# A change to a kernel

A Trainium2 kernel in raw Bass. Each change is traced through the code before it is run; then its result is given, and at the end why.

## The inputs

From the reference program:

~~~python
kernel_name = 'mk_gps_d1_gnn_r8_bf3e38'
~~~

The reference program's inputs, by name, type and shape:

~~~text
x: float32 [1250, 768]
src: int32 [21250]
dst: int32 [21250]
L0_gnn_norm_g: float32 [768]
L0_gnn_norm_b: float32 [768]
L0_gnn_W1: float32 [768, 768]
L0_gnn_a_src1: float32 [4, 192]
L0_gnn_a_dst1: float32 [4, 192]
L0_gnn_b1: float32 [768]
L0_gnn_W2: float32 [768, 192]
L0_gnn_a_src2: float32 [2, 96]
L0_gnn_a_dst2: float32 [2, 96]
L0_gnn_b2: float32 [192]
L0_gnn_Wu: float32 [960, 768]
L0_gnn_bu: float32 [768]
L0_mix_qkv_w: float32 [768, 2304]
L0_mix_qkv_b: float32 [2304]
L0_mix_proj_w: float32 [768, 768]
L0_mix_proj_b: float32 [768]
L0_mix_fc1_w: float32 [768, 3072]
L0_mix_fc1_b: float32 [3072]
L0_mix_fc2_w: float32 [3072, 768]
L0_mix_fc2_b: float32 [768]
L0_mix_ln1_w: float32 [768]
L0_mix_ln1_b: float32 [768]
L0_mix_ln2_w: float32 [768]
L0_mix_ln2_b: float32 [768]
L0_ffn_router_w: float32 [4, 768]
L0_ffn_router_b: float32 [4]
L0_ffn_w1: float32 [4, 768, 1536]
L0_ffn_b1: float32 [4, 1536]
L0_ffn_w2: float32 [4, 1536, 768]
L0_ffn_b2: float32 [4, 768]
L0_ffn_ln_g: float32 [768]
L0_ffn_ln_b: float32 [768]
~~~

## The kernel

This version passes the check below. Parts that the changes do not touch are left out, as marked.

~~~python
from contextlib import ExitStack
import concourse.bass as bass
from concourse import mybir
N = 1250
D = 768
TP = 125
NT = N // TP
CH = 418
NCH = 3
NS = CH * NCH
CHUNKS = ((0, 418), (418, 416), (834, 416))
P = 128
KT = D // P
# ... lines 14 to 21 left out
NEG = 0.2
HD = 64
NHEAD = D // HD
EXP, TOPK = 4, 2
GK = 4
# ... lines 27 to 41 left out
        self.eng, self.sem, self.n = eng, sem, 0
    def link(self, ins):
        ins.then_inc(self.sem, 1)
        self.n = self.n + 1
        self.eng.wait_ge(self.sem, self.n)
# ... lines 47 to 57 left out
PG_WU, PG_W1, PG_W2, PG_WB, PG_KV, PG_Q, PG_PJ, PG_MLP = 0, 6, 12, 14, 16, 28, 34, 40
NRAW = 3
# ... lines 60 to 67 left out
def page_landed(i):
    return 16 * sum(page_loads(p) for p in range(i % NRAW, i + 1, NRAW))
# ... lines 70 to 84 left out
    last = (t + 1) * TP - 1
    return max(c for c, (a, n) in enumerate(CHUNKS) if a <= last)
XFIRST = 3
def x_tiles(t):
    return (t - XFIRST,) if t >= XFIRST else ()
def ln_tiles(t):
    return {1: (0, 1, 2, 3), 2: (4, 5, 6, 7), 3: (8, 9)}.get(t, ())
# ... lines 92 to 98 left out
def gps_layer(nc, A, out):
    ctx = ExitStack()
    with ctx:
# ... lines 102 to 110 left out
        follow("pe_side", ("c0_mm", KT), ("ssb_mm", NT), ("ssb2_mm", NT), ("xm_tr", NT), ("l_tr", NT), ("y_tr", NT))
# ... lines 112 to 120 left out
        def sem(name):
            name = kept.get(name, (name, 0))[0]
            if name not in sems:
                sems[name] = ctx.enter_context(nc.semaphore(name))
            return sems[name]
        def at(name, value):
            return sem(name), value + kept.get(name, (name, 0))[1]
# ... lines 128 to 135 left out
        md_d = dram("md_d", (NT, TP, N), fp32)
# ... lines 137 to 139 left out
        ones = sb("ones", [P, TP], fp32)
        ones_row = sb("ones_row", [1, P], fp32)
        tri = sb("tri", [NT, NT], fp32)
        V = sb("V", [P, NV], fp32)
# ... lines 144 to 148 left out
        S = sb("S", [TP, NT, 8], fp32)
# ... lines 150 to 161 left out
        zsel = sb("zsel", [NHEAD, KT, P], f32r)
# ... lines 163 to 165 left out
        raw = [sb(f"raw{q}", [P, D], fp32) for q in range(NRAW)]
# ... lines 167 to 186 left out
        def pages(tag, ks):
            return [(f"{tag}_{h}{k}", page, f32r) for k in ks for h in ("hi", "lo")]
        RX = area([("X_hi", [P, KT, N], f32r), ("X_lo", [P, KT, N], f32r)],
                  [(f"PT{q}", [TP, N], fp32) for q in range(2)] + [(f"md{q}", [TP, N], fp32) for q in range(2)]
                  + [("G2", [TP, NT, H2, C2 + 1], fp32), ("ssb2", [TP, H2, N], fp32), ("rr0", [TP, N], fp32), ("o1h", [P, KT, TP + 1], f32r),
                     ("o1l", [P, KT, TP + 1], f32r), ("out1_0", [TP, D], fp32), ("out1_1", [TP, D], fp32),
                     ("dg2_0", [TP, H2, TP], fp32), ("dg2_1", [TP, H2, TP], fp32), ("pr2", [TP, 4, C2], fp32)],
                  [(f"PT{q}_", [TP, N], fp32) for q in range(2)] + [(f"md{q}_", [TP, N], fp32) for q in range(2)]
                  + [("G2_", [TP, NT, H2, C2 + 1], fp32), ("ssb2_", [TP, H2, N], fp32), ("rr0_", [TP, N], fp32), ("out2_0", [TP, H2 * C2], fp32),
# ... lines 196 to 198 left out
        RT = area([("TOK", [TP, NT, D], fp32)],
# ... lines 200 to 203 left out
                  [(f"q_{h}{q}", [P, CH], f32r) for q in range(QRING) for h in ("hi", "lo")] + [("KVf", [P, KT, P + 2], fp32)],
                  [("TK", [TP, NT, D], fp32)])
        RM = area([("iota", [TP, NS], fp16), ("D1z", [TP, TP], fp16), ("identb", [TP, TP], bf16), ("Zs", [TP, 2 * CH + TP], bf16)]
# ... lines 207 to 214 left out
                  + [(f"mds{q}", [TP, N], fp32) for q in range(2)],
                  pages("w1", range(KT)), pages("kv0", range(KT)), pages("wq", range(KT)),
# ... lines 217 to 219 left out
                  [(f"h{k}{b}", [P, N], f32r) for b, k in ((0, "h"), (0, "l"), (1, "h"), (1, "l"), (2, "h"), (2, "l"), (3, "h"))])
        RW = area(pages("wu", range(KT)),
                  [(f"sm{q}", [TP, N], fp32) for q in range(3)] + [("ssb", [TP, H1, N], fp32)],
                  pages("kv1", range(KT)), pages("wp", range(KT)),
                  [("hl3", [P, N], f32r)] + pages("dw", range(GK)) + [(f"b2r{e}", [TP, D], fp32) for e in range(TOPK)])
        RE = area([("bbc", [P, KT, TP], fp32), ("c0", [TP, D], fp32), ("a1", [TP, 2, D], fp32), ("bu", [TP, D], fp32),
                   ("xu0", [TP, D], fp32), ("xu1", [TP, D], fp32), ("fx", [P, KT, TP], fp32)],
# ... lines 227 to 229 left out
                  + [(f"wb_{h}{k}", [C2, D], f32r) for k in range(H2) for h in ("hi", "lo")] + [("rr1", [TP, N], fp32)],
                  [(f"{k}{q}", [P, CH], fp32) for k in ("qe", "qr", "zb", "at") for q in range(2)]
                  + [("zr", [NHEAD, CH], fp32)] + [(f"z_{k}{q}", [NHEAD, CH], f32r) for q in range(2) for k in ("hi", "lo")]
                  + [ ("kd", [P, KT, NHEAD], fp32), ("kd_hi", [P, KT, NHEAD], f32r), ("kd_lo", [P, KT, NHEAD], f32r),
                     ("n_hi", [P, KT, P], f32r), ("n_lo", [P, KT, P], f32r)],
                  [(f"uw_{k}{u}", [P, KT, P], f32r) for u in range(3) for k in ("hi", "lo")]
                  + [(f"tr{q}", [P, CH], fp32) for q in range(3)] + [("m_e", [P, CH], fp32), ("m_n", [P, CH], fp32)],
                  [(f"x2s{q}", [TP, D], fp32) for q in range(3)] + [(f"ftx{q}", [P, KT, TP], fp32) for q in range(2)])
        X_hi, X_lo, TOK, G, TK = RX["X_hi"], RX["X_lo"], RT["TOK"], RT["G"], RT["TK"]
        def page_list(area_, tag, n=KT):
            return [(area_[f"{tag}_hi{k}"], area_[f"{tag}_lo{k}"]) for k in range(n)]
        wu, w1, wq, wp, dw = (page_list(*a) for a in ((RW, "wu"), (RM, "w1"), (RM, "wq"), (RW, "wp"), (RW, "dw", GK)))
# ... lines 242 to 248 left out
        X = [(X_hi[:, k, :], X_lo[:, k, :]) for k in range(KT)]
# ... lines 250 to 255 left out
        def vcol(name, k, parts=P):
            if isinstance(k, int):
                return V[0:parts, VC[name] + k:VC[name] + k + 1]
            return V[0:parts, ds(k + VC[name], 1)]
# ... lines 260 to 267 left out
        def edge_sums(t):
            return pb if t in (1, XFIRST) else pa
        def graph_slot(u):
            return wide(pa if u >= NT - XFIRST - 1 and (u - NT + XFIRST) % 2 else pb, 0)
        def columns(t):
            return slice(t * TP, (t + 1) * TP)
# ... lines 274 to 277 left out
        def _(sp):
            vst = RM["t0_0"]
            for v, name in enumerate(("src", "dst")):
# ... lines 281 to 290 left out
            def rows_page(i, W, k, c=0):
                page_load(i, (raw[i % NRAW][:], W.rearrange("(k p) n -> k p n", p=P)[k, :, c:c + D]))
            def page_load(i, *srcs):
                if i >= NRAW:
                    sp.wait_ge(*at("bw_split", i - NRAW + 1))
                for dst, src in srcs:
                    sp.dma_start(dst, src).then_inc(sem(f"bw_in{i % NRAW}"), 16)
            for n in range(3):
                for t in ln_tiles(n + 1):
                    sp.dma_start(TOK[:, t, :], x_t[t]).then_inc(sem(f"x_in{n}"), 16)
                if n == 0:
                    for k in range(3):
                        rows_page(PG_WU + k, A["gnn_Wu"][0:D, :], k)
            sp.dma_start(rb[:], A["ffn_router_b"].rearrange("(a n) -> a n", a=1)).then_inc(sem("rb_in"), 16)
            sp.dma_start(RE["bu"][:], A["gnn_bu"].partition_broadcast(TP)).then_inc(sem("bu_in"), 16)
            sp.dma_start(RE["xu1"][:], A["mix_fc2_b"].partition_broadcast(TP)).then_inc(sem("bu_in"), 16)
            sp.dma_start(RE["a1"][:, 0, :], A["gnn_a_src1"].rearrange("h c -> (h c)").partition_broadcast(TP)).then_inc(sem("a1_in"), 16)
            sp.dma_start(RE["a1"][:, 1, :], A["gnn_a_dst1"].rearrange("h c -> (h c)").partition_broadcast(TP)).then_inc(sem("a1_in"), 16)
            def graph_tile(u):
                sp.wait_ge(*at("wt_ev", u + 1))
                sp.dma_start(wt_d[u], RE[f"xu{u % 2}"][:]).then_inc(sem(f"wt_out{u % 2}"), 16)
                if u + 2 < NT:
                    sp.wait_ge(*at(f"wt_out{u % 2}", 16 * (u // 2 + 1)))
                    sp.dma_start(RE[f"xu{u % 2}"][:], x_t[u + 2]).then_inc(sem(f"xu_in{u % 2}"), 16)
            for t in range(NT):
                if t >= XFIRST + 2:
                    graph_tile(t - XFIRST - 2)
# ... lines 318 to 328 stand in the diff
                if t == 2:
                    sp.wait_ge(*at("bu_ok", 1))
                    sp.dma_start(RE["xu0"][:], x_t[0]).then_inc(sem("xu_in0"), 16)
# ... lines 332 to 340 stand in the diff
                page_load(i, (raw[i % NRAW][:, 0:n * C1].rearrange("p (k n) -> p k n", n=C1), w2s[:, 4 * k:4 * k + n, :]))
            for k in range(H2):
                i = PG_WB + k
                page_load(i, (raw[i % NRAW][0:C2, :], A["gnn_Wu"][D + k * C2:D + (k + 1) * C2, :]))
            def count_loads(L):
                t, s = L % NT, L % 2
                if L >= 2:
                    l2, p = divmod(L - 2, NT)
                    sp.wait_ge(*at("at_mn", (STEPS1 + H2 * (p + 1)) if l2 else H1 * (p + 1)))
                sp.dma_start(RX[f"md{s}"][:], md_d[t]).then_inc(sem(f"md_in{s}"), 16)
            def kv_load(g, k):
                i = kv_page(g, k)
                rows = A["mix_qkv_w"].rearrange("(k p) n -> k p n", p=P)[k]
                page_load(i, (raw[i % NRAW][:, 0:HD2], rows[:, D + g * HD2:D + (g + 1) * HD2]),
                          (raw[i % NRAW][:, HD2:D], rows[:, 2 * D + g * HD2:2 * D + (g + 1) * HD2]))
            sp.wait_ge(*at("g_mm", NT))
            for s in range(2):
                sp.wait_ge(*at(f"md_out{s}", 16 * NT // 2))
# ... lines 359 to 406 left out
            def block_page(i, src):
                page_load(i, (raw[i % NRAW][:].rearrange("p (k n) -> p k n", k=KT), src))
# ... lines 409 to 419 left out
            for k in range(GK):
                page_load(down_page(0, k), (raw[down_page(0, k) % NRAW][:], fc2[k]))
            for g in range(1, MLP_GROUPS):
                for b in range(GK):
                    block_page(up_page(g, b), fc1[:, :, (GK * g + b) * P:(GK * g + b + 1) * P])
                for k in range(GK):
                    page_load(down_page(g, k), (raw[down_page(g, k) % NRAW][:], fc2[GK * g + k]))
# ... lines 427 to 432 left out
            for e in range(TOPK):
                ei_ = sp.value_load(rti[0:1, e:e + 1], min_val=0, max_val=EXP - 1)
                for g in range(EXP_GROUPS):
                    G_ = MLP_GROUPS + EXP_GROUPS * e + g
                    for b in range(GK):
                        src = w1e[:, ds(ei_, 1), :, (GK * g + b) * P:(GK * g + b + 1) * P]
                        block_page(up_page(G_, b), src.rearrange("p e k n -> p (e k) n"))
# ... lines 440 to 446 left out
                    for k in range(GK):
                        src = w2e[:, ds(ei_, 1), GK * g + k:GK * g + k + 1, :]
                        page_load(down_page(G_, k), (raw[down_page(G_, k) % NRAW][:], src.rearrange("p e k n -> p (e k n)")))
# ... lines 450 to 462 left out
        def _(pe):
            def token_tile(slot, t, blocks, weights, pages_=None):
                cols = columns(t)
                for k, ((xh_, xl_), (wh_, wl_)) in enumerate(zip(blocks, weights)):
                    if pages_ is not None and t == 0:
                        pe.wait_ge(*at("bw_split", pages_[k] + 1))
# ... lines 469 to 473 left out
            def six_transposes(bank4, bank2, src):
                for m in range(KT):
                    last = nc.tensor.transpose(six(bank4, bank2, m), src[:, m * P:(m + 1) * P], ident[0:TP, 0:TP])
# ... lines 477 to 479 left out
            pe.wait_ge(*at("cst", 2))
# ... lines 481 to 499 left out
            def edge_counts(t):
# ... lines 501 to 503 left out
                if t == 1:
                    pe.wait_ge(*at("v_cp", 1))
                if t >= 2:
                    pe.wait_ge(*at("e_sb", t - 1 if t <= XFIRST + 1 else t))
# ... lines 508 to 521 left out
            def x_transposes(u):
                pe.wait_ge(*at("ln_xn", u + 1))
                if u:
                    pe.wait_ge(*at("x_ev", u))
                else:
                    pe.wait_ge(*at("e_sb", XFIRST + 1))
                six_transposes(pb[:, 3, :], pb[:, 2, :], TOK[:, u, :]).then_inc(sem("x_tr"), 1)
            def graph_product(u):
                pe.wait_ge(*at("x_lo", u + 1))
                if u == NT - XFIRST - 1:
                    pe.wait_ge(*at("e_sb", NT))
                if u:
                    pe.wait_ge(*at("wt_ev", u if u < NT - XFIRST - 1 else u - 1))
                token_tile(graph_slot(u), u, X, wu, [PG_WU + k for k in range(KT)]).then_inc(sem("wt_mm"), 1)
            def constant_row(k):
                i = PG_W1 + k
                pe.wait_ge(*at("bbc", 1))
                pe.wait_ge(*at(f"bw_in{i % NRAW}", page_landed(i)))
                for c in range(2):
                    last = nc.tensor.matmul(pa[0:TP, 2 + c, 0:HD2], RE["bbc"][:, k, :], raw[i % NRAW][:, c * HD2:(c + 1) * HD2],
                                            start=(k == 0), stop=(k == KT - 1))
                last.then_inc(sem("c0_mm"), 1)
            pe.wait_ge(*at("bnd", 1))
            pe.wait_ge(*at("c_const", 4))
            for t in range(NT):
                edge_counts(t)
                for u in x_tiles(t):
# ... lines 549 to 551 left out
            for u in range(NT - XFIRST, NT):
                x_transposes(u)
                if u == NT - XFIRST:
# ... lines 555 to 562 left out
            def spread(t):
# ... lines 564 to 566 left out
                nc.tensor.matmul(pa[0:TP, t % 3, 0:H1 * TP], ones[0:TP, :], RE[f"dg{t % 2}"][:].rearrange("p h n -> p (h n)"),
                                 start=True, stop=True).then_inc(sem("ssb_mm"), 1)
            pe.wait_ge(*at("x_ev", NT))
            for t in range(NT):
# ... lines 571 to 576 left out
                token_tile(wide(pb, (t + 1) % 2), t, X, w1, [PG_W1 + k for k in range(KT)]).then_inc(sem("g_mm"), 1)
# ... lines 578 to 606 left out
            def second_layer(t):
                pe.wait_ge(*at("o1_lo", t + 1))
                pe.wait_ge(*at("bw_split", PG_W2 + 2))
# ... lines 610 to 627 left out
            def out2_wu(t):
                pe.wait_ge(*at("o2_lo", t + 1))
                pe.wait_ge(*at("bw_split", PG_WB + H2))
# ... lines 631 to 685 left out
            def q_job(r):
# ... lines 687 to 690 left out
                for kk in range(KT):
                    if r == 0:
                        pe.wait_ge(*at("bw_split", PG_Q + kk + 1))
# ... lines 694 to 709 left out
            def q_apply(r):
# ... lines 711 to 719 left out
                for n, z_ in enumerate((RE[f"z_hi{c % 2}"], RE[f"z_lo{c % 2}"])):
                    last = nc.tensor.matmul(den[:, 0:w], zsel[:, m, :], z_[:, 0:w], start=(n == 0), stop=(n == 1))
# ... lines 722 to 759 left out
            for t in range(3, NT):
                project(t)
                for u in {3: (0, 1), 4: (2, 3)}.get(t, (t - 1,)):
                    tile_back(u)
            def back_to_features(src, t):
                return six_transposes(pb[:, 2 * (t % 2), :], pb[:, 2 * (t % 2) + 1, :], src)
            def up_job(group, b, c, j):
                o, n = CHUNKS[c]
                wh_, wl_ = uw[(GK * group + b) % 3]
                pe.wait_ge(*at("bw_split", up_page(group, b) + 1))
                if j >= 4:
                    pe.wait_ge(*at("up_act", j - 3))
                for kk in range(KT):
                    for q, (w_, x_) in enumerate(((wh_, X_hi), (wh_, X_lo), (wl_, X_hi))):
# ... lines 774 to 832 left out
        def _(pool):
            ch = Chain(pool, sem("pool_chain"))
            g_ = nc.gpsimd
            zf = RW["sm0"][0:NHEAD, 0:D].rearrange("p (m a n) -> p m a n", m=KT, a=2)
# ... lines 837 to 839 left out
            g_.memset(zf, 0.0)
            g_.memset(ones[:], 1.0)
# ... lines 842 to 847 left out
            g_.affine_select(out=ident[:], in_=ident[:], compare_op=ALU.not_equal, fill=1.0, base=0,
                             pattern=[[-1, P]], channel_multiplier=1).then_inc(sem("cst"), 1)
            g_.affine_select(out=tri[:], in_=tri[:], compare_op=ALU.is_ge, fill=1.0, base=0,
                             pattern=[[-1, NT]], channel_multiplier=1).then_inc(sem("cst"), 1)
# ... lines 852 to 861 left out
                g_.affine_select(out=m, in_=m, compare_op=ALU.not_equal, fill=1.0, base=0,
                                 pattern=[[-1, TP]], channel_multiplier=1).then_inc(sem("c_const"), 1)
            blocks = bdiag[:].rearrange("p (a n) -> p a n", n=HD)
            ch.link(g_.affine_select(out=blocks, in_=blocks, compare_op=ALU.is_ge, fill=0.0, base=0,
                                     pattern=[[-HD, 2], [0, HD]], channel_multiplier=1))
            g_.affine_select(out=blocks, in_=blocks, compare_op=ALU.is_ge, fill=0.0, base=HD - 1,
                             pattern=[[HD, 2], [0, HD]], channel_multiplier=-1)
            ch.link(g_.affine_select(out=kdm[:], in_=kdm[:], compare_op=ALU.is_ge, fill=0.0, base=0,
                                     pattern=[[P, KT], [-HD, NHEAD]], channel_multiplier=1))
            ch.link(g_.affine_select(out=kdm[:], in_=kdm[:], compare_op=ALU.is_ge, fill=0.0, base=HD - 1,
                                     pattern=[[-P, KT], [HD, NHEAD]], channel_multiplier=-1))
            ch.link(g_.affine_select(out=zf, in_=zf, compare_op=ALU.not_equal, fill=1.0, base=0,
                                     pattern=[[-2, KT], [-1, 2], [0, HD]], channel_multiplier=1))
            ch.link(g_.tensor_copy(zsel[:].rearrange("p m (a n) -> p m a n", a=2), zf))
            def split(i, hi, lo, src):
                pool.wait_ge(*at(f"bw_in{i % NRAW}", page_landed(i)))
                ch.link(g_.tensor_copy(hi, src))
# ... lines 879 to 915 stand in the diff
            pool.wait_ge(*at("g_mm", NT))
            g_.memset(RX["G2"][:, :, :, C2:C2 + 1], 1.0).then_inc(sem("g2_one"), 1)
            pool.wait_ge(*at("g_s", NT))
            pool.wait_ge(*at("ssb_mm", NT))
            for k in range(2):
                i, n = PG_W2 + k, (4, 2)[k]
                w = RE[f"w2c{k}"]
                split(i, w[:, :, 0:C1], w[:, :, C1:2 * C1], raw[i % NRAW][:, 0:n * C1].rearrange("p (k n) -> p k n", n=C1))
            for k in range(H2):
                i = PG_WB + k
                split(i, wbp[k][0][:], wbp[k][1][:], raw[i % NRAW][0:C2, :])
            for k in range(KT):
                split_page(kv_page(0, k), kvw[0][k])
# ... lines 929 to 932 left out
            for t in range(NT):
                xs = RT[f"xs{t % 2}"]
                pool.wait_ge(*at(f"xs_in{t % 2}", 16 * (t // 2 + 1)))
                g_.tensor_scalar(xs[:], xs[:], rs[:, 2, t:t + 1], None, ALU.mult).then_inc(sem("xs_sc"), 1)
                if t == 2:
                    pool.wait_ge(*at("at_tr", 3 * STEPS))
                if 2 <= t < 2 + KT:
                    split_page(kv_page(1, t - 2), kvw[1][t - 2])
            pool.wait_ge(*at("kv_mm", NT))
            for k in range(KT):
                split_page(PG_Q + k, wq[k])
            pool.wait_ge(*at("kvf", 2))
            KVf, kd = RT["KVf"], RE["kd"]
            for m in range(KT):
                last = g_.tensor_scalar(kd[:, m, :], kdm[:, m, :], KVf[:, m, P:P + 1], None, ALU.mult)
            ch.link(last)
            ch.link(g_.tensor_copy(RE["kd_hi"][:], kd[:]))
            g_.tensor_tensor(RE["kd_lo"][:], kd[:], RE["kd_hi"][:].bitcast(fp32), ALU.subtract)
            for m in range(KT):
                last = g_.tensor_tensor(KVf[:, m, 0:P], KVf[:, m, 0:P], bdiag[:], ALU.mult)
            ch.link(last)
            ch.link(g_.tensor_copy(RE["n_hi"][:], KVf[:, :, 0:P]))
            g_.tensor_tensor(RE["n_lo"][:], KVf[:, :, 0:P], RE["n_hi"][:].bitcast(fp32), ALU.subtract).then_inc(sem("mats"), 1)
            pool.wait_ge(*at("kv_mm", 2 * NT))
            for k in range(KT):
                split_page(PG_PJ + k, wp[k])
            def blocks_view(ap):
                return ap.rearrange("p (k n) -> p k n", k=KT)
            def up_split(group, b):
# ... lines 962 to 965 left out
                split(i, uw[u % 3][0][:], uw[u % 3][1][:], blocks_view(raw[i % NRAW][:]))
            def down_split(group, k):
                if group:
                    pool.wait_ge(*at("dn_mm", NT * group))
                split_page(down_page(group, k), dw[k])
            def tile_bias(t):
                pool.wait_ge(*at(f"l_in{t % 3}", 32 * (t // 3 + 1)))
                g_.tensor_tensor(RM[f"xn{t % 3}"][:], RM[f"xn{t % 3}"][:], RM["pb_row"][:], ALU.add).then_inc(sem("l_pre"), 1)
# ... lines 974 to 997 left out
            for t in range(NT):
                pool.wait_ge(*at(f"X2_in{t}", 16))
                g_.tensor_tensor(X2[:, t, :], X2[:, t, :], bt[:], ALU.add).then_inc(sem("f_x2"), 1)
            for t in range(NT - 1):
                pool.wait_ge(*at("f_x2", t + 1))
                pool.wait_ge(*at("f_m", t + 1))
                g_.tensor_tensor(TK[:, t, :], TK[:, t, :], X2[:, t, :], ALU.add).then_inc(sem("f_o"), 1)
        @block.scalar
        def _(act):
            A_ = nc.scalar.activation
            act.wait_ge(*at("v_tr", 1))
            A_(V[:, 0:NV1], pb[:, 0, 0:NV1], ACT.Copy)
            A_(V[:, NV1:NV1 + NV2], pb[:, 0, P:P + NV2], ACT.Copy)
            A_(V[0:C2, VC["gnn_b2"]:VC["gnn_b2"] + 2], pb[0:C2, 0, 2 * P:2 * P + 2], ACT.Copy).then_inc(sem("v_cp"), 1)
            eps = {name: V[0:TP, VC[name]:VC[name] + 1] for name in ("eps5", "eps8")}
            def x_out(u):
                act.wait_ge(*at("x_tr", u + 1))
                for n, dst in enumerate((X_hi[:, :, columns(u)], RE["fx"][:])):
                    if n and u:
                        act.wait_ge(*at("x_lo", u))
# ... lines 1018 to 1023 stand in the diff
                    a, b = tiles[0], tiles[-1] + 1
                    act.wait_ge(*at("ln_ag", b))
                    A_(ve[:, 0, a:b], mv[:, a:b, 1], ACT.Sqrt, bias=eps["eps5"]).then_inc(sem("ln_sd"), 1)
                if t == 5:
                    act.wait_ge(*at("ln_v", 1))
                    A_(ve[:, 2, :], ve[:, 1, :], ACT.Sqrt, bias=eps["eps5"])
                    A_(ve[:, 3, :], ve[:, 1, :], ACT.Sqrt, bias=eps["eps8"]).then_inc(sem("ln_sd"), 1)
                t0, mds = RM[f"t0_{t % 2}"], RM[f"mds{t % 2}"]
                act.wait_ge(*at("e_acc", t + 1))
                if t >= 2:
                    act.wait_ge(*at("e_md", t - 1))
                A_(t0[:].rearrange("p (c n) -> p c n", c=NCH), edge_sums(t)[0:TP, 0:NCH, 0:CH], ACT.Copy).then_inc(sem("e_sb"), 1)
                for u in x_tiles(t):
                    x_out(u)
                act.wait_ge(*at("e_sb", t + 1))
                if t >= 2:
                    act.wait_ge(*at(f"md_out{t % 2}", 16 * (t // 2)))
                A_(mds[:], t0[:, 0:N], ACT.Relu, scale=-BIG, bias=V[0:TP, VC["big"]:VC["big"] + 1])
                A_(t0[:, 0:N], t0[:, 0:N], ACT.Ln, bias=V[0:TP, VC["tiny"]:VC["tiny"] + 1]).then_inc(sem("e_ln"), 1)
                if tiles:
# ... lines 1044 to 1051 stand in the diff
                act.wait_ge(*at("ssb_mm", t + 1))
                A_(RW["ssb"][:, :, columns(t)], pa[0:TP, t % 3, 0:H1 * TP].rearrange("p (h n) -> p h n", h=H1), ACT.Copy,
                   scale=-NEG).then_inc(sem("ssb_ev"), 1)
            for t in range(NT):
                act.wait_ge(*at("g_s", t + 1))
                if t >= 2:
                    act.wait_ge(*at("ssb_mm", t - 1))
                for h in range(H1):
                    last = A_(RE[f"dg{t % 2}"][:, h, :], ident[0:TP, 0:TP], ACT.Identity, scale=S[:, t, h:h + 1])
                last.then_inc(sem("dg"), 1)
                if t >= 1:
# ... lines 1063 to 1067 left out
            def above(i):
# ... lines 1069 to 1071 left out
                src = RW["ssb"][:, h, :] if layer == 1 else RX["ssb2"][:, h, :]
                A_(rr[i % 2][:], src, ACT.Relu, scale=-(1 - NEG) / NEG, bias=s_dst(i)).then_inc(sem("at_r"), 1)
            def least_above(i):
                j = i % 4
                act.wait_ge(*at("at_mn", i + 1))
                A_(nb[:, 4 + j:5 + j], mx[:, j:j + 1], ACT.Relu, scale=-(1 - NEG) / NEG, bias=s_dst(i)).then_inc(sem("at_r1"), 1)
            def minus_max(i):
                j = i % 4
                act.wait_ge(*at("at_r1", i + 1))
                A_(nb[:, j:j + 1], nb[:, 4 + j:5 + j], ACT.Identity, scale=-1.0, bias=mx[:, j:j + 1]).then_inc(sem("at_nb"), 1)
            def weights(i):
# ... lines 1083 to 1085 left out
                A_(sm[i % 3][:], sm[i % 3][:], ACT.Exp, bias=nb[:, j:j + 1]).then_inc(sem("at_ex"), 1)
            def back_out(i):
# ... lines 1088 to 1090 left out
                A_(RX[f"PT{i % 2}"][:, 0:4 * TP], pa[0:TP, 0, 0:4 * TP], ACT.Copy).then_inc(sem("at_e0"), 1)
            def divided(i):
# ... lines 1093 to 1099 left out
                A_(dst, sums(i)[0:TP, 0:n], ACT.Identity, scale=rden[:, j:j + 1]).then_inc(sem("at_n"), 1)
            def out1_high(t):
# ... lines 1102 to 1104 left out
                for m in range(KT):
                    last = A_(RX["o1h"][:, m, 0:TP], six(pb[:, 2, :], pb[:, 3, :], m), ACT.Identity, bias=vcol("gnn_b1", m))
                last.then_inc(sem("o1_hi"), 1)
            def h2_out(t):
                act.wait_ge(*at("h2_mm", t + 1))
                A_(RX["G2"][:, t, :, 0:C2], pb[0:TP, 1, C1:2 * C1].rearrange("p (g n) -> p g n", g=H2), ACT.Copy).then_inc(sem("h2_lo"), 1)
            def diagonals2(t):
# ... lines 1112 to 1114 left out
                for h in range(H2):
                    last = A_(RX[f"dg2_{t % 2}"][:, h, :], ident[0:TP, 0:TP], ACT.Identity, scale=S2[:, t, h:h + 1])
                last.then_inc(sem("dg2"), 1)
            def scores2_out(t):
                act.wait_ge(*at("ssb2_mm", t + 1))
                A_(RX["ssb2"][:, :, columns(t)], pb[0:TP, 1, 0:H2 * TP].rearrange("p (h n) -> p h n", h=H2), ACT.Copy,
                   scale=-NEG).then_inc(sem("ssb2_ev"), 1)
            def out2_high(t):
# ... lines 1123 to 1125 left out
                for g in range(H2):
                    last = A_(RX["o2h"][:, g, 0:TP], pb[0:C2, 2, g * P:g * P + TP], ACT.Identity, bias=vcol("gnn_b2", g, C2))
# ... lines 1128 to 1173 left out
            def x_out(t):
                act.wait_ge(*at("xm_tr", t + 1))
                if t >= 2:
                    act.wait_ge(*at("xm_lo", t - 1))
                for m in range(KT):
                    last = A_(RT[f"ft{t % 2}"][:, m, :], six(pa[:, 1, :], pa[:, 2, :], m), ACT.Identity,
                              scale=vcol("mix_ln1_w", m), bias=vcol("mix_ln1_b", m))
                last.then_inc(sem("xm_ev"), 1)
            x_out(0)
            x_out(1)
            for n in range(2 * NT):
                kx, ke = RT[f"kx{n % 2}"], RT[f"ke{n % 2}"]
                act.wait_ge(*at("kv_ev", n + 1))
                A_(ke[:], kx[:], ACT.Exp)
                A_(kx[:], kx[:], ACT.Relu).then_inc(sem("k_act"), 1)
                if n + 2 < NT:
                    x_out(n + 2)
            def q_parts(r):
# ... lines 1192 to 1195 left out
                A_(RE[f"qe{r % 2}"][:, 0:w], pb[:, r % 2, 0:w], ACT.Exp, bias=vcol("mix_qkv_b", m))
                A_(RE[f"qr{r % 2}"][:, 0:w], pb[:, r % 2, 0:w], ACT.Relu, bias=vcol("mix_qkv_b", m)).then_inc(sem("q_e"), 1)
            def z_out(r):
# ... lines 1199 to 1202 left out
                A_(RE[f"zb{r % 2}"][:, 0:w], apply_banks(r)[1][:, 0:w], ACT.Copy).then_inc(sem("z_cp"), 1)
# ... lines 1204 to 1209 left out
            def root(tag, t, name):
                act.wait_ge(*at(f"{tag}_ag", t + 1))
                A_(ve[:, 3, t:t + 1], mv[:, t, 1:2], ACT.Sqrt, bias=eps[name]).then_inc(sem(f"{tag}_sd"), 1)
            def normal(tag, t, out_, in_):
                act.wait_ge(*at(f"{tag}_rs", t + 1))
                A_(out_, in_, ACT.Identity, scale=rs[:, 0, t:t + 1], bias=nm[:, t:t + 1]).then_inc(sem(f"{tag}_xh"), 1)
            def l_features(t):
# ... lines 1217 to 1219 left out
                for m in range(KT):
                    last = A_(RM[f"ftl{t % 2}"][:, m, :], six(*apply_banks(t), m), ACT.Identity,
                              scale=vcol("mix_ln2_w", m), bias=vcol("mix_ln2_b", m))
                last.then_inc(sem("l_ev"), 1)
            def y_features(t):
# ... lines 1225 to 1227 left out
                for m in range(KT):
                    last = A_(RE[f"ftx{t % 2}"][:, m, :], six(pb[:, 2 * (t % 2), :], pb[:, 2 * (t % 2) + 1, :], m), ACT.Copy,
                              accum_out=psums[:, t, m:m + 1])
                last.then_inc(sem("y_ev"), 1)
            for t in range(NT):
# ... lines 1233 to 1236 left out
                else:
                    for u in {3: (0, 1), 4: (2, 3)}.get(t, (t - 1,)):
# ... lines 1239 to 1243 left out
            def up(group, func, bias):
                for n, (b, c) in enumerate(up_order(group)):
# ... lines 1246 to 1250 left out
                    last = A_(RE[f"tr{j % 3}"][:, 0:w], pb[:, j % 4, 0:w], ACT.Identity if func == "mish" else func, bias=bias(b))
                    if func == "mish":
                        if j >= 1:
                            act.wait_ge(*at("h_lo", j))
                        last = A_(RE["m_e"][:, 0:w], pb[:, j % 4, 0:w], ACT.Exp, bias=bias(b))
                    last.then_inc(sem("up_act"), 1)
            for g in range(MLP_GROUPS):
                up(g, ACT.Gelu, lambda b: vcol("mix_fc1_b", GK * g + b))
# ... lines 1259 to 1265 left out
            A_(rt[0:1, 17:18], rt[0:1, 16:17], ACT.Exp).then_inc(sem("r_e"), 1)
            act.wait_ge(*at("r_idx", 1))
            for e in range(TOPK):
                er = act.value_load(rti[0:1, e:e + 1], min_val=0, max_val=EXP - 1)
                def ups(func):
                    for g in range(EXP_GROUPS):
                        up(MLP_GROUPS + EXP_GROUPS * e + g, func, lambda b: vcol("ffn_b1", er * (2 * KT) + GK * g + b))
# ... lines 1273 to 1283 left out
        def _(dve):
# ... lines 1285 to 1300 left out
            ch.link(v.scalar_tensor_tensor(out=bb[:, 1, :], in0=pb[0:NT, 2, P:P + NEP], scalar=bc[:, 6:7],
                                           in1=bb[:, 0, :], op0=ALU.is_ge, op1=ALU.mult))
            v.tensor_tensor(bb[:, 2, :], bb[:, 1, :], ix[:, 0, :], ALU.mult)
            ch.link(v.tensor_tensor(bb[:, 3, :], bb[:, 1, :], ix[:, 1, :], ALU.mult))
            v.tensor_reduce(bc[:, 4:5], bb[:, 2, :], AX.X, ALU.max)
            ch.link(v.tensor_reduce(bc[:, 3:4], bb[:, 3, :], AX.X, ALU.max))
            ch.link(v.tensor_scalar(bc[:, 5:6], bc[:, 3:4], -1.0, float(NEP), ALU.mult, ALU.add))
            ch.link(v.tensor_scalar(bc[:, 0:1], bc[:, 5:6], float(NEP - 1), None, ALU.min))
            ch.link(v.scalar_tensor_tensor(out=bc[:, 1:2], in0=bc[:, 0:1], scalar=1.0, in1=bc[:, 4:5],
                                           op0=ALU.add, op1=ALU.max))
            ch.link(v.tensor_tensor(bc[:, 3:4], bc[:, 1:2], bc[:, 0:1], ALU.subtract))
            ch.link(v.tensor_scalar(bc[:, 4:5], bc[:, 3:4], 0.5, 0.25, ALU.mult, ALU.add))
            ch.link(v.tensor_scalar(bc[:, 5:6], bc[:, 4:5], 8388608.0, None, ALU.add))
            v.tensor_scalar(bc[:, 2:3], bc[:, 5:6], -8388608.0, None, ALU.add).then_inc(sem("e_bc"), 1)
# ... lines 1315 to 1317 left out
            def one_hots(t):
# ... lines 1319 to 1321 left out
                with dve.Fori(0, loops) as p:
                    for q in range(RING):
                        first = 2 * p + p0 + q // 2
                        dve.wait_ge(*at(f"oh_used{q}", p + before + 1))
                        v.tensor_scalar(RM[f"D1h{q}"][:], RM["iota"][:, columns(t)],
# ... lines 1327 to 1336 left out
            def token_norms(t):
                tiles = ln_tiles(t)
                a, b = tiles[0], tiles[-1] + 1
                dve.wait_ge(*at("ln_ag", b))
                dve.wait_ge(*at("ln_sd", t))
                ch.link(v.reciprocal(rs[:, 0, a:b], ve[:, 0, a:b]))
                v.scalar_tensor_tensor(out=nm[:, a:b], in0=mv[:, a:b, 0], scalar=-1.0, in1=rs[:, 0, a:b],
                                       op0=ALU.mult, op1=ALU.mult).then_inc(sem("ln_rs"), 1)
            def graph_rows(u):
                xu = RE[f"xu{u % 2}"]
                dve.wait_ge(*at(f"xu_in{u % 2}", 16 * (u // 2 + 1)))
# ... lines 1348 to 1360 stand in the diff
                if t == 4:
                    ch.link(v.tensor_tensor(ve[:, 1, :], mv[:, :, 1], rs[:, 0, :], ALU.mult))
                    v.tensor_tensor(ve[:, 1, :], ve[:, 1, :], rs[:, 0, :], ALU.mult).then_inc(sem("ln_v"), 1)
# ... lines 1364 to 1373 stand in the diff
            dve.wait_ge(*at("xn_out", 16 * NT))
            for t in range(NT):
                dve.wait_ge(*at("g_mm", t + 1))
                for c in range(2):
                    last = v.scalar_tensor_tensor(out=G[:, t, 2 * c:2 * c + 2, 0:C1],
                                                  in0=pb[0:TP, 2 * ((t + 1) % 2) + c, 0:HD2].rearrange("p (h n) -> p h n", h=2), scalar=rs[:, 1, t:t + 1],
                                                  in1=RE["c0"][:, c * HD2:(c + 1) * HD2].rearrange("p (h n) -> p h n", h=2), op0=ALU.mult, op1=ALU.add)
                last.then_inc(sem("g_ev"), 1)
                if t == 0:
                    dve.wait_ge(*at("a1_in", 32))
                    for s in range(2):
                        dve.wait_ge(*at(f"wt_out{s}", 16 * NT // 2))
                dve.wait_ge(*at("g_ev", t + 1))
                for k in range(2):
                    for h in range(H1):
                        last = v.scalar_tensor_tensor(out=RE["pr"][:, 4 * k + h, :], in0=G[:, t, h, 0:C1], scalar=1.0,
                                                      in1=RE["a1"][:, k, h * C1:(h + 1) * C1], op0=ALU.mult, op1=ALU.mult,
# ... lines 1391 to 1393 left out
            v.tensor_scalar(Sp[:], S[:, :, 4:8], 1 - NEG, None, ALU.mult).then_inc(sem("sn"), 1)
            def masked(i):
# ... lines 1396 to 1401 left out
                src = RW["ssb"][:, h, :] if layer == 1 else RX["ssb2"][:, h, :]
                v.tensor_tensor_reduce(out=sm[i % 3][:], in0=src, in1=RX[f"md{L % 2}"][:], scale=1.0, scalar=3e38,
                                       op0=ALU.add, op1=ALU.min, accum_out=mx[:, i % 4:i % 4 + 1]).then_inc(sem("at_mn"), 1)
            def slopes(i):
                dve.wait_ge(*at("at_mn", i + 1))
                dve.wait_ge(*at("at_r", i + 1))
                v.scalar_tensor_tensor(out=sm[i % 3][:], in0=sm[i % 3][:], scalar=-1.0, in1=rr[i % 2][:], op0=ALU.mult, op1=ALU.add
# ... lines 1409 to 1422 left out
            def out1_low(t):
                dve.wait_ge(*at("o1_hi", t + 1))
                for m in range(KT):
                    last = v.scalar_tensor_tensor(out=RX["o1l"][:, m, 0:TP], in0=six(pb[:, 2, :], pb[:, 3, :], m), scalar=vcol("gnn_b1", m),
                                                  in1=RX["o1h"][:, m, 0:TP].bitcast(fp32), op0=ALU.add, op1=ALU.subtract)
                last.then_inc(sem("o1_lo"), 1)
            def scores2(t):
                rows = RX["G2"][:, t, :, 0:C2]
                dve.wait_ge(*at("h2_lo", t + 1))
                v.tensor_tensor(rows, pb[0:TP, 1, 0:C1].rearrange("p (g n) -> p g n", g=H2), rows, ALU.add).then_inc(sem("h2_ev"), 1)
# ... lines 1433 to 1435 left out
                for k in range(2):
                    for h in range(H2):
                        last = v.scalar_tensor_tensor(out=RX["pr2"][:, 2 * k + h, :], in0=RX["G2"][:, t, h, 0:C2], scalar=1.0,
                                                      in1=RE["a2"][:, 2 * k + h, :], op0=ALU.mult, op1=ALU.mult,
                                                      accum_out=S2[:, t, 2 * k + h:2 * k + h + 1])
                last.then_inc(sem("g2_s"), 1)
            def out2_low(t):
                dve.wait_ge(*at("o2_hi", t + 1))
                for g in range(H2):
                    last = v.scalar_tensor_tensor(out=RX["o2l"][:, g, 0:TP], in0=pb[0:C2, 2, g * P:g * P + TP], scalar=vcol("gnn_b2", g, C2),
                                                  in1=RX["o2h"][:, g, 0:TP].bitcast(fp32), op0=ALU.add, op1=ALU.subtract)
                last.then_inc(sem("o2_lo"), 1)
            def graph_out(t):
# ... lines 1449 to 1451 left out
                v.tensor_tensor(w2(xw[:]), pb[0:TP, 0:2, 0:HD2], w2(xw[:]), ALU.add).then_inc(sem("xg_ev"), 1)
# ... lines 1453 to 1468 left out
            v.tensor_scalar(S2p[:], S2[:, :, 2:4], 1 - NEG, None, ALU.mult).then_inc(sem("sn"), 1)
# ... lines 1470 to 1484 left out
            def split_tile(t, ft, ready, done):
                cols = columns(t)
                dve.wait_ge(*at(ready, t + 1))
                ch.link(v.tensor_copy(X_hi[:, :, cols], ft))
                v.tensor_tensor(X_lo[:, :, cols], ft, X_hi[:, :, cols].bitcast(fp32), ALU.subtract).then_inc(sem(done), 1)
# ... lines 1490 to 1495 left out
            for n in range(2 * NT):
# ... lines 1497 to 1502 left out
                v.tensor_tensor(kx[:], pb[0:TP, 2 * s, 0:HD2], RT[f"kvb{g}"][:, 0, :], ALU.add)
                v.tensor_tensor(vt[:, :, 0:P], pb[0:TP, 2 * s + 1, 0:HD2].rearrange("p (m n) -> p m n", n=P),
                                RT[f"kvb{g}"][:, 1, :].rearrange("p (m n) -> p m n", n=P), ALU.add).then_inc(sem("kv_ev"), 1)
# ... lines 1506 to 1508 left out
                v.scalar_tensor_tensor(out=kt[:], in0=ke[:], scalar=1.0, in1=kx[:], op0=ALU.min, op1=ALU.add).then_inc(sem("k_ok"), 1)
# ... lines 1510 to 1514 left out
            def queries(r):
# ... lines 1516 to 1519 left out
                ch.link(v.scalar_tensor_tensor(out=qe, in0=qe, scalar=1.0, in1=qr, op0=ALU.min, op1=ALU.add))
# ... lines 1521 to 1523 left out
                v.tensor_tensor(ql, qe, qh.bitcast(fp32), ALU.subtract).then_inc(sem("q_lo"), 1)
            def denominators(c):
# ... lines 1526 to 1532 left out
                v.tensor_tensor(zl, zr, zh.bitcast(fp32), ALU.subtract).then_inc(sem("z_ok"), 1)
            def attended(r):
# ... lines 1535 to 1538 left out
                ch.link(v.tensor_tensor(at_, apply_banks(r)[0][:, 0:w], zb, ALU.mult))
                ch.link(v.tensor_copy(X_hi[:, m, o:o + w], at_))
                v.tensor_tensor(X_lo[:, m, o:o + w], at_, X_hi[:, m, o:o + w].bitcast(fp32), ALU.subtract).then_inc(sem("att"), 1)
# ... lines 1542 to 1551 left out
            def moments(tag, t, src):
                for k in range(2):
                    last = v.bn_stats(st[:, t, k, :], src[:, k * HD2:(k + 1) * HD2])
# ... lines 1555 to 1557 left out
            def scales(tag, t):
# ... lines 1559 to 1561 left out
                v.scalar_tensor_tensor(out=nm[:, t:t + 1], in0=mv[:, t, 0:1], scalar=-1.0, in1=rs[:, 0, t:t + 1],
                                       op0=ALU.mult, op1=ALU.mult).then_inc(sem(f"{tag}_rs"), 1)
            def residual(t):
                dve.wait_ge(*at("l_xh", t + 1))
                v.tensor_tensor(TK[:, t, :], TK[:, t, :], RM[f"xg{t % 3}"][:], ALU.add).then_inc(sem("l_tok"), 1)
            for t in range(NT):
                dve.wait_ge(*at("pj_mm", t + 1))
                dve.wait_ge(*at("l_pre", t + 1))
                v.tensor_tensor(w2(TK[:, t, :]), project_slot(t), w2(RM[f"xn{t % 3}"][:]), ALU.add).then_inc(sem("l_x1"), 1)
# ... lines 1571 to 1586 left out
            def hidden(group, mish=None, hook=lambda n: None):
                for n, (b, c) in enumerate(up_order(group)):
# ... lines 1589 to 1592 left out
                    if mish:
                        ex, n2 = RE["m_e"][:, 0:w], RE["m_n"][:, 0:w]
                        mish.link(v.tensor_scalar(ex, ex, 1e9, None, ALU.min))
                        mish.link(v.scalar_tensor_tensor(out=n2, in0=ex, scalar=2.0, in1=ex, op0=ALU.add, op1=ALU.mult))
                        mish.link(v.tensor_scalar(ex, n2, 2.0, None, ALU.add))
                        mish.link(v.reciprocal(ex, ex))
                        mish.link(v.tensor_tensor(n2, n2, ex, ALU.mult))
                        mish.link(v.tensor_tensor(z, z, n2, ALU.mult))
                    v.tensor_copy(hb_hi[b][:, o:o + w], z).then_inc(sem("h_hi"), 1)
                    dve.wait_ge(*at("h_hi", j + 1))
                    v.tensor_tensor(hb_lo[b][:, o:o + w], z, hb_hi[b][:, o:o + w].bitcast(fp32), ALU.subtract).then_inc(sem("h_lo"), 1)
                    hook(n)
            def down(group, t, scale=None, out_=None):
# ... lines 1606 to 1609 left out
                if scale is None:
                    ins = v.tensor_tensor(w2(out_), wide(pa, t % 2), w2(tok), ALU.add)
                else:
                    ins = v.scalar_tensor_tensor(out=w2(out_), in0=wide(pa, t % 2), scalar=scale, in1=w2(tok), op0=ALU.mult, op1=ALU.add)
# ... lines 1614 to 1635 left out
            v.tensor_scalar(pooled[:], pooled[:], 1.0 / N, None, ALU.mult).then_inc(sem("r_pool"), 1)
# ... lines 1637 to 1642 left out
            v.tensor_tensor(rt[0:1, 16:17], rt[0:1, 9:10], rt[0:1, 8:9], ALU.subtract).then_inc(sem("r_d"), 1)
# ... lines 1644 to 1646 left out
            v.tensor_tensor(rt[0:1, 21:22], rt[0:1, 20:21], rt[0:1, 17:18], ALU.mult).then_inc(sem("r_gates"), 1)
# ... lines 1648 to 1651 left out
            def out_bias(e):
                row = RW[f"b2r{e}"]
                def add(n):
                    if n == 1:
                        dve.wait_ge(*at("b2_in", 16 * (e + 1)))
                    if 2 <= n < 2 + NT:
# ... lines 1658 to 1660 left out
                        v.scalar_tensor_tensor(out=TK[:, t, :], in0=row[:], scalar=gate[0:TP, e:e + 1], in1=TK[:, t, :],
                                               op0=ALU.mult, op1=ALU.add).then_inc(sem("b2_add"), 1)
# ... lines 1663 to 1679 left out
            def gained(t):
# ... lines 1681 to 1683 left out
                v.tensor_tensor(TK[:, t, :], TK[:, t, :], RW["b2r0"][:], ALU.mult).then_inc(sem("f_m"), 1)
# ... lines 1685 to 1695 left out
            v.tensor_tensor(TK[:, NT - 1, :], TK[:, NT - 1, :], RX["X2"][:, NT - 1, :], ALU.add).then_inc(sem("f_last"), 1)
# ... lines 1697 to 1715 left out
~~~

## The check

Each version is built for the chip and then run in the instruction-level simulator with its race detector on. The run must end, and the outputs must be finite and agree with the reference within bounds. A version can fail by a data race, a semaphore race, a deadlock, NaN or inf, wrong values, a read of memory that it has not written, or a refusal by the build. The simulator fills memory that was never written with NaN and refuses most reads of bytes that still belong to an earlier tile.

## Change 1, to the kernel above

~~~diff
--- before.py
+++ after.py
@@ -318,11 +318,11 @@
                 for u in ln_tiles(t - 1):
                     sp.wait_ge(*at("ln_xn", u + 1))
                     sp.dma_start(xn_d[u], TOK[:, u, :]).then_inc(sem("xn_out"), 16)
-                sp.wait_ge(*at("e_md", t + 1))
-                sp.dma_start(md_d[t], RM[f"mds{t % 2}"][:]).then_inc(sem(f"md_out{t % 2}"), 16)
                 if t == 0:
                     for k in range(3, KT):
                         rows_page(PG_WU + k, A["gnn_Wu"][0:D, :], k)
+                sp.wait_ge(*at("e_md", t + 1))
+                sp.dma_start(md_d[t], RM[f"mds{t % 2}"][:]).then_inc(sem(f"md_out{t % 2}"), 16)
                 if t == XFIRST + 1:
                     for k in range(3):
                         rows_page(PG_W1 + k, A["gnn_W1"], k)
@@ -332,9 +332,10 @@
                     sp.dma_start(RE["xu1"][:], x_t[1]).then_inc(sem("xu_in1"), 16)
             for u in range(NT - XFIRST - 2, NT):
                 graph_tile(u)
-                if u >= NT - 3:
-                    k = u - (NT - 3) + 3
+                for k in {NT - 5: (3, 4), NT - 4: (5,)}.get(u, ()):
+                    sp.wait_ge(*at("c0_mm", k - 2))
                     rows_page(PG_W1 + k, A["gnn_W1"], k)
+            sp.wait_ge(*at("c0_mm", KT))
             w2s = A["gnn_W2"].rearrange("(k p) n -> p k n", p=P)
             for k in range(2):
                 i, n = PG_W2 + k, (4, 2)[k]
@@ -879,37 +880,6 @@
                 g_.tensor_tensor(lo, src, hi.bitcast(fp32), ALU.subtract).then_inc(sem("bw_split"), 1)
             def split_page(i, pair):
                 split(i, pair[0][:], pair[1][:], raw[i % NRAW][:])
-            for k in range(3):
-                split_page(PG_WU + k, wu[k])
-            pool.wait_ge(*at("bu_in", 32))
-            g_.tensor_tensor(RE["bu"][:], RE["bu"][:], RE["xu1"][:], ALU.add).then_inc(sem("bu_ok"), 1)
-            pool.wait_ge(*at("v_cp", 1))
-            for k in range(KT):
-                last = g_.tensor_scalar(RE["bbc"][:, k, :], ones[:], vcol("gnn_norm_b", k), None, ALU.mult)
-            last.then_inc(sem("bbc"), 1)
-            def x_low(u):
-                pool.wait_ge(*at("x_ev", u + 1))
-                g_.tensor_tensor(X_lo[:, :, columns(u)], RE["fx"][:], X_hi[:, :, columns(u)].bitcast(fp32), ALU.subtract
-                                 ).then_inc(sem("x_lo"), 1)
-            for t in range(NT):
-                t0 = RM[f"t0_{t % 2}"]
-                mds = RM[f"mds{t % 2}"]
-                for u in x_tiles(t):
-                    x_low(u)
-                pool.wait_ge(*at("e_ln", t + 1))
-                g_.tensor_tensor(mds[:], mds[:], t0[:, 0:N], ALU.subtract).then_inc(sem("e_md"), 1)
-                if 1 <= t < 4:
-                    split_page(PG_WU + t + 2, wu[t + 2])
-            for s in range(2):
-                pool.wait_ge(*at(f"md_out{s}", 16 * NT // 2))
-            for k in range(KT):
-                if k < XFIRST:
-                    x_low(NT - XFIRST + k)
-                i = PG_W1 + k
-                src = raw[i % NRAW]
-                pool.wait_ge(*at("c0_mm", k + 1))
-                ch.link(g_.tensor_scalar(src[:], src[:], vcol("gnn_norm_g", k), None, ALU.mult))
-                split_page(i, w1[k])
             pool.wait_ge(*at("x_tr", NT))
             pool.wait_ge(*at("xn_out", 16 * NT))
             g_.memset(G[:, :, :, C1:C1 + 1], 1.0).then_inc(sem("g_one"), 1)
@@ -1018,6 +988,15 @@
                     A_(dst[:, 0:4, :], pb[:, 3, 0:4 * TP].rearrange("p (m n) -> p m n", m=4), ACT.Copy)
                     last = A_(dst[:, 4:6, :], pb[:, 2, 0:2 * TP].rearrange("p (m n) -> p m n", m=2), ACT.Copy)
                 last.then_inc(sem("x_ev"), 1)
+            def page_high(i, hi, **kw):
+                act.wait_ge(*at(f"bw_in{i % NRAW}", page_landed(i)))
+                A_(hi[:], raw[i % NRAW][:], **kw).then_inc(sem("bw_hi"), 1)
+            act.wait_ge(*at("cst", 2))
+            for k in range(KT):
+                last = A_(RE["bbc"][:, k, :], ones[:], ACT.Copy, scale=vcol("gnn_norm_b", k))
+            last.then_inc(sem("bbc"), 1)
+            for k in range(3):
+                page_high(PG_WU + k, wu[k][0], func=ACT.Copy)
             for t in range(NT):
                 tiles = ln_tiles(t - 1)
                 if tiles:
@@ -1044,8 +1023,18 @@
                     act.wait_ge(*at("ln_rs", t - 1))
                     for u in tiles:
                         A_(TOK[:, u, :], TOK[:, u, :], ACT.Identity, scale=rs[:, 0, u:u + 1], bias=nm[:, u:u + 1]).then_inc(sem("ln_xn"), 1)
-            for u in range(NT - XFIRST, NT):
-                x_out(u)
+                if t == 1:
+                    for k in range(3, KT):
+                        page_high(PG_WU + k, wu[k][0], func=ACT.Copy)
+            x_out(NT - 3)
+            for k in range(KT):
+                if k == 2:
+                    x_out(NT - 2)
+                    for s in range(2):
+                        act.wait_ge(*at(f"md_out{s}", 16 * NT // 2))
+                if k == 3:
+                    x_out(NT - 1)
+                page_high(PG_W1 + k, w1[k][0], func=ACT.Copy, scale=vcol("gnn_norm_g", k))
             act.wait_ge(*at("c0_mm", KT))
             A_(w2(RE["c0"][:]), pa[0:TP, 2:4, 0:HD2], ACT.Copy).then_inc(sem("c0_ev"), 1)
             def scores_out(t):
@@ -1348,13 +1337,29 @@
                 ch.link(v.tensor_tensor(xu[:], xu[:], RE["bu"][:], ALU.add))
                 dve.wait_ge(*at("wt_mm", u + 1))
                 v.tensor_tensor(w2(xu[:]), graph_slot(u), w2(xu[:]), ALU.add).then_inc(sem("wt_ev"), 1)
+            def edge_table(t):
+                mds = RM[f"mds{t % 2}"]
+                dve.wait_ge(*at("e_ln", t + 1))
+                v.tensor_tensor(mds[:], mds[:], RM[f"t0_{t % 2}"][:, 0:N], ALU.subtract).then_inc(sem("e_md"), 1)
+            def x_low(u):
+                dve.wait_ge(*at("x_ev", u + 1))
+                v.tensor_tensor(X_lo[:, :, columns(u)], RE["fx"][:], X_hi[:, :, columns(u)].bitcast(fp32), ALU.subtract
+                                ).then_inc(sem("x_lo"), 1)
+            def page_low(i, pair, gain=1.0):
+                dve.wait_ge(*at("bw_hi", i + 1))
+                v.scalar_tensor_tensor(out=pair[1][:], in0=raw[i % NRAW][:], scalar=gain, in1=pair[0][:].bitcast(fp32),
+                                       op0=ALU.mult, op1=ALU.subtract).then_inc(sem("bw_split"), 1)
             dve.wait_ge(*at("bnd", 1))
             dve.wait_ge(*at("e_ec", 1))
             dve.wait_ge(*at("c_const", 4))
             for t in range(NT):
                 one_hots(t)
+                for u in x_tiles(t - 1):
+                    x_low(u)
                 if ln_tiles(t - 1):
                     token_norms(t - 1)
+                for k in {0: (0, 1, 2), 2: (3, 4, 5)}.get(t, ()):
+                    page_low(PG_WU + k, wu[k])
                 if ln_tiles(t):
                     dve.wait_ge(*at(f"x_in{t - 1}", 16 * len(ln_tiles(t))))
                     token_moments(t)
@@ -1364,10 +1369,34 @@
                 if t == 5:
                     dve.wait_ge(*at("ln_sd", 4))
                     v.reciprocal(rs[:, 1:3, :], ve[:, 2:4, :]).then_inc(sem("ln_r"), 1)
+                if t == 2:
+                    dve.wait_ge(*at("bu_in", 32))
+                    v.tensor_tensor(RE["bu"][:], RE["bu"][:], RE["xu1"][:], ALU.add).then_inc(sem("bu_ok"), 1)
+                    dve.wait_ge(*at("bu_ok", 1))
                 if t >= XFIRST + 2:
                     graph_rows(t - XFIRST - 2)
-            for u in range(NT - XFIRST - 2, NT):
-                graph_rows(u)
+                if t:
+                    edge_table(t - 1)
+            def gained_page(k):
+                page_low(PG_W1 + k, w1[k], vcol("gnn_norm_g", k))
+            x_low(NT - 4)
+            edge_table(NT - 1)
+            x_low(NT - 3)
+            gained_page(0)
+            gained_page(1)
+            graph_rows(NT - 5)
+            x_low(NT - 2)
+            for s in range(2):
+                dve.wait_ge(*at(f"md_out{s}", 16 * NT // 2))
+            gained_page(2)
+            graph_rows(NT - 4)
+            x_low(NT - 1)
+            gained_page(3)
+            graph_rows(NT - 3)
+            gained_page(4)
+            graph_rows(NT - 2)
+            gained_page(5)
+            graph_rows(NT - 1)
             dve.wait_ge(*at("ln_r", 1))
             dve.wait_ge(*at("c0_ev", 1))
             dve.wait_ge(*at("x_tr", NT))
~~~

### Trace

1. The hunks, in diff order.
 - SP, t loop: the loads of pages 3..5 (gnn_Wu) move ahead of the `e_md` wait at t=0. Touches `raw`, `bw_in*`, `bw_split`.
 - SP, tail: W1 pages 9, 10 load after graph_tile(5) and page 11 after graph_tile(6), with new waits on `c0_mm` 1, 2, 3. A wait for `c0_mm` 6 then precedes the W2 pages.
 - Pool: loses the Wu splits, the `bu` add, `bbc`, `x_low`, the `e_md` subtract, the `md_out` waits, and the W1 scaling and splits.
 - Act, start: new `page_high`, `bbc` after `cst` 2, and `wu[0..2]` hi halves; new semaphore `bw_hi`.
 - Act, loop and tail: `wu[3..5]` hi at t=1; x_out(7..9) interleaved with six W1 hi halves; `md_out` waits at k=2.
 - DVE: new `edge_table`, `x_low`, `page_low`, the `bu` add, and a rearranged tail.

2. SP t=0. Page 3 waits for `bw_split` 1. DVE at t=0 runs one_hots(0) and then page_low(0..2), which wait for `bw_hi` 1..3. Act raises those before its own t loop, needing only `bw_in0..2` (issued in the first SP loop), `cst` 2, `v_tr` and the V copies. Does SP's later `e_md` 1 feed back? It comes from edge_table(0) in DVE's t=1, which needs `e_ln` 1 from Act t=0. No cycle there.

3. Pages 3..5. Act writes the hi halves at the end of t=1, before its t=2 `ln_sd`. DVE reads them at t=2 after token_norms(1), which waits for that `ln_sd` 1. Act does not wait for DVE t=2 in between, so this closes. `bw_split` is 6 afterwards, which is what SP's page 8 at t=4 needs.

4. Middle trip, t=6. Act x_out(3) needs `x_lo` 3, that is x_low(2), run in DVE's t=6 by `x_tiles(t - 1)`. It follows one_hots(6), which PE consumes in edge_counts(6). Act already needs `e_acc` 7 there, so this adds no cycle. Act's `e_md` 5 is edge_table(4), at the end of DVE t=5. The exact PE lines interleaving graph_product with x_transposes (549 to 551) are left out; DVE's graph_rows(1) at t=6 needs graph_product(1), whose input x_low(1) ran at DVE t=5. Nothing printed shows a cycle.

5. `raw` reuse in the tail. Page 9 overwrites slot 0, read by Act (hi), DVE (lo) and PE `constant_row(0)`. `bw_split` 7 implies `bw_hi` 7, so it covers the first two; `c0_mm` 1 covers PE. Pages 10 and 11 use `c0_mm` 2, 3 and `bw_split` 8, 9. Page 12 has `c0_mm` 6 and `bw_split` 10. Closed. The in-place scaling is gone: the gain is applied in Act's copy and in `scalar=gain`, so `constant_row` still reads unscaled rows.

6. Tail order. DVE: x_low(6), edge_table(9), x_low(7), gained 0 and 1, graph_rows(5), x_low(8), `md_out`, gained 2. Act: x_out(7) needs `x_lo` 7 = x_low(6); pages 6, 7; x_out(8) needs `x_lo` 8 = x_low(7); `md_out` 80 each needs `e_md` 10 = edge_table(9). All come earlier on DVE. gained 3 needs page 9, hence `wt_ev` 6 = graph_rows(5), earlier again. The PE order at lines 555 to 562 is left out.

7. W1 hi halves in RM. Act writes `w1` hi 0 and 1 before the `md_out` waits. RM starts with `iota`, `D1z`, `identb`, `Zs` (2508+250+250+1922 = 4930 bytes); `e_acc` 10 orders PE's reads there, and through them DVE's one-hots, before Act. Whether `t0` or `mds` lies below byte 9216 depends on lines 207 onwards, left out. Not settled, and not relied on.

8. New operands. Act copying with `scale=vcol(...)` takes a [P,1] operand, which the engine allows; DVE `scalar_tensor_tensor` reads SBUF tensors starting at partition 0. `bbc` reads `V`, written by Act itself and published by `v_cp`; whether a wait on it stands between is in part behind left-out lines. `ones` comes from Pool's memset, ahead of the two `cst` instructions; whether a link separates it from them is also unseen.

9. Wu hi halves in RW: who else used those bytes? `RW = area(pages("wu", ...), [sm0, sm1, sm2, ssb], ...)` gives alternative layouts of one area. `wu_hi0` is the first entry of the first list and `sm0` the first of the second, so both start at the area's base. Pool has `zf = RW["sm0"][0:NHEAD, 0:D]...`: partitions 0..11, 768 fp32, bytes 0..3071. A `wu` page takes a whole `raw` tile, [128, 768], so `wu_hi0` also covers bytes 0..3071 on all partitions.

10. Pool's accesses to `zf`: `g_.memset(zf, 0.0)` early, then, after `ident`, `tri`, `c_const`, `blocks` and `kdm`, the `affine_select(out=zf, ...)` and finally `tensor_copy(zsel..., zf)`. In the old code Pool itself ran `split_page(PG_WU + k, wu[k])` after these, with each `zf` step under `ch.link`, so the write of `wu_hi0` followed the last read.

11. Is the new write ordered after them? Act's `page_high(PG_WU + 0, wu[0][0])` is preceded by `v_tr` 1, `cst` 2 and `bw_in0`. `cst` 2 is met by the `ident` and `tri` selects, which precede the `zf` select in Pool's program. `v_tr` comes from PE, whose first printed wait is also `cst` 2. `bw_in0` counts a DMA into `raw[0]`, issued without any printed wait on Pool. Even `c_const` 4, which Act does not take here, is raised before the `zf` select. The links on the `zf` select and copy increment `pool_chain`, on which only Pool waits. The Trainium skill's architecture page says engines run in parallel and are ordered only through semaphores. So Pool's write and read of `zf` and Act's write of `wu_hi0` are unordered on the same bytes.

12. Consequence: Act may overwrite the selector pattern before Pool copies it to `zsel`, or Pool's select may damage rows 0..11 of `wu_hi0`. Either would also give wrong values, but the detector meets the unordered pair first, near the start of the kernel.

13. Weighing. Steps 2 to 6 close on the printed lines, apart from unseen PE order; step 7 is open. Step 11 is a missing order present on every schedule: moving the Wu split off Pool dropped Pool's linked order that protected `zf`. The forecast is a data race in RW between Pool's `zf` accesses and Act's first `page_high`.

Verdict before the run: it fails with a data race (chance of passing: 7 in 100).

### Result

The version failed with a data race.

~~~text
RaceCondition: Single-core race (core 0)
READ(V) without proper synchronization with prior op WRITE(V) which is Activation instruction #1, but this READ is only synchronized with Activation instructions through #0.
Prior Instruction I-13184 : ACT Activation wait:S[pe_once]>=1 out=[dt.float32@V_set:[[150, 128], [1, 72]]] in=[dt.float32@pb_set:[[2048, 128], [1, 72]], 0, 1, 0] func=ActivationFunctionType.Copy 
Current Instruction I-13188 : ACT Activation wait:S[cst]>=2 out=[dt.float32@bbc_set:[[750, 128], [1, 125]]] in=[dt.float32@ones_set:[[125, 128], [1, 125]], 0, dt.float32@V_set+6:[[150, 128], [1, 1]], 0] func=ActivationFunctionType.Copy 
~~~

## Trying a fix

The message says that the `bbc` copy, I-13188, reads `V_set+6`, which I-13184, Act's instruction #1, wrote; the read is ordered only through #0 and waits only for `cst` 2. The change moved `bbc` from Pool, where `v_cp` 1 was awaited, to Act and dropped that wait. Sharing an engine does not complete the `V` writes. The last `V` copy raises `v_cp`, so waiting for 1 there also covers the later `vcol` gains. Step 11's separate fault remains behind it: `cst` 2 precedes Pool's `zf` select and its copy to `zsel`, while Act's first `page_high` writes the same bytes. A third `cst` increment on that copy, awaited by Act, orders both; Pool's wait for 3 replaces the link.

~~~diff
--- before.py
+++ after.py
@@ -874,5 +874,6 @@
             ch.link(g_.affine_select(out=zf, in_=zf, compare_op=ALU.not_equal, fill=1.0, base=0,
                                      pattern=[[-2, KT], [-1, 2], [0, HD]], channel_multiplier=1))
-            ch.link(g_.tensor_copy(zsel[:].rearrange("p m (a n) -> p m a n", a=2), zf))
+            g_.tensor_copy(zsel[:].rearrange("p m (a n) -> p m a n", a=2), zf).then_inc(sem("cst"), 1)
+            pool.wait_ge(*at("cst", 3))
             def split(i, hi, lo, src):
                 pool.wait_ge(*at(f"bw_in{i % NRAW}", page_landed(i)))
@@ -992,5 +993,6 @@
                 act.wait_ge(*at(f"bw_in{i % NRAW}", page_landed(i)))
                 A_(hi[:], raw[i % NRAW][:], **kw).then_inc(sem("bw_hi"), 1)
-            act.wait_ge(*at("cst", 2))
+            act.wait_ge(*at("v_cp", 1))
+            act.wait_ge(*at("cst", 3))
             for k in range(KT):
                 last = A_(RE["bbc"][:, k, :], ones[:], ACT.Copy, scale=vcol("gnn_norm_b", k))
~~~

Act now reads `V` only after `v_cp` and writes `wu_hi0` only after Pool has finished with `zf`. The third `cst` increment follows chain waits after the first two, so waits for 2 should stay safe, and no semaphore is added. The risks are a left-out use of `cst`, a left-out Pool wait that needs Act, the RM layout of step 7 and the unseen PE order. A pass is somewhat more likely than not. Chance of passing: 66 in 100.

The patched version passed the check.

The run confirms that the patched version passes the simulator's check; it was not run on a chip. The patch cures the reported `V` pair with `v_cp` and, on the printed lines, the `zf` pair with the third `cst` increment. Neither hunk was tested alone. It gives up the overlap of the `bbc` copies, which need no `zsel`, with Pool's setup after `cst` 2; the wait for `cst` 3 could stand just before the first `page_high`, with a wait for `cst` 2 kept before the `bbc` copies, which read `ones` (not run).

## Why change 1 failed

The rule comes from the message: a read needs a wait or an explicit drain that covers its writer's completion, even when both are on one engine; the increment of a later `V` copy, `v_cp`, covers the first copy as well. Before the change, `pool.wait_ge(*at("v_cp", 1))` protected the `bbc` reads, and Pool's own linked order protected `zf`. Once the first `wu` hi half is written by Act, that pair needs a semaphore across engines.

Whether a chip is harmed by the `V` pair is unclear: the Trainium skill's vector engine page measured stale `scale` reads between consecutive ScalarE instructions with an accumulator output, but here two more `V` copies stand between, and for VectorE one intervening instruction removed the effect (not run). The `zf` pair crosses engines without any printed order, a likely harm (not run).

The trace in hindsight. The forecast of a data race was right, but by another pair than the reported one. Step 11 decided it, and its `zf` race stands on the printed lines: the patched version orders that pair with `cst` 3, though no run shown reports it.

Step 8 touched the cause but is false in "in part behind left-out lines": every line from the `V` copies to the `bbc` loop is printed, and none waits on `v_cp`.

Step 10, "each `zf` step under `ch.link`": `g_.memset(zf, 0.0)` is not linked; the select and copy are.

Step 12, "the detector meets the unordered pair first": it met the `V` pair first. Step 13's "data race in RW" names the wrong memory; it is `V`.

Steps 4, 6 and 7 left points on omitted lines; the patched version settles the cycle doubts and the RM overlap for the simulator.

To carry over. When work moves to another engine, keep the order that the waits before it gave to its operands, for instance by the same wait or by another that covers it, and check operands which the new engine itself wrote: here the moved `bbc` lost its `v_cp` wait, and Act's program order did not satisfy the checker.
